# A change to a kernel

A Trainium2 kernel in raw Bass. Each change is traced through the code before it is run; then its result is given, and at the end why.

## The inputs

The reference program's inputs, by name, type and shape:

~~~text
L0_attn_hidden_states: float32 [32, 256, 128]
L0_attn_rel_pos: float32 [1]
L0_attn_Wq: float32 [128, 128]
L0_attn_Wk: float32 [128, 128]
L0_attn_Wv: float32 [128, 128]
L0_attn_Wo: float32 [128, 128]
L0_ffn_w_router: float32 [16, 128]
L0_ffn_gate_up_proj: float32 [16, 128, 512]
L0_ffn_down_proj: float32 [16, 256, 128]
L0_ffn_w_gate: float32 [256, 128]
L0_ffn_w_up: float32 [256, 128]
L0_ffn_w_down: float32 [128, 256]
L1_attn_Wq: float32 [128, 128]
L1_attn_bq: float32 [128]
L1_attn_Wk: float32 [128, 128]
L1_attn_bk: float32 [128]
L1_attn_Wv: float32 [128, 128]
L1_attn_bv: float32 [128]
L1_attn_Wo: float32 [128, 128]
L1_attn_bo: float32 [128]
L1_ffn_attention_mask: float32 [4, 1, 512, 512]
L1_ffn_position_ids: int32 [4, 512]
L1_ffn_router_w: float32 [128, 1]
L1_ffn_router_b: float32 [1]
L1_ffn_wq: float32 [128, 128]
L1_ffn_wk: float32 [128, 128]
L1_ffn_wv: float32 [128, 128]
L1_ffn_wo: float32 [128, 128]
L1_ffn_w1: float32 [128, 512]
L1_ffn_w2: float32 [512, 128]
L1_ffn_ln1: float32 [128]
L1_ffn_ln2: float32 [128]
~~~

## The kernel

This version passes the check below. Parts that the changes do not touch are left out, as marked.

~~~python
from contextlib import ExitStack
import numpy as np
import concourse.bass as bass
from concourse import mybir
F32 = mybir.dt.float32
BF16 = mybir.dt.bfloat16
I32 = mybir.dt.int32
U32 = mybir.dt.uint32
ALU = mybir.AluOpType
ACT = mybir.ActivationFunctionType
AX = mybir.AxisListType
P = 128
B, S, D = 32, 256, 128
TPS = S // P
NT = B * TPS
# ... lines 16 to 23 stand in the diff
NX = NT + NE
def after(engine, sem, count):
    if isinstance(count, int) and count <= 0:
        return
    engine.wait_ge(sem, count)
def after_apart(engine, sem, count, always):
    engine.wait_ge(*always)
    after(engine, sem, count)
def pipeline(engine, steps, n, first):
    def written(it):
        for step, lag in steps:
            if 0 <= it - lag < n:
                step(it - lag, (it - lag) % 2, (it - lag) // 2)
    for it in range(first):
        written(it)
    with engine.Fori(first // 2, n // 2) as k:
        for turn in range(2):
            for step, lag in steps:
                c = turn - lag
                step(k * 2 + c, c % 2, k + c // 2)
    for it in range(n, n + 1 + max(lag for _, lag in steps)):
        written(it)
FIRST = 8
X_PARTS = (1, 4, 8, B)
class Memory:
# ... lines 49 to 57 left out
    def sbuf(self, name, shape, dtype=F32):
        return self.ctx.enter_context(self.nc.sbuf_tensor(name, shape, dtype))
    def psum(self, name, shape, dtype=F32):
        return self.ctx.enter_context(self.nc.psum_tensor(name, shape, dtype))
    def sem(self, name):
        self.sems.append(self.nc.alloc_semaphore(name))
        return self.sems[-1]
def retention_phase(nc, w, keep):
    with Memory(nc) as m:
        x_sb, h2_all, h2T_all, logits_all = keep["x"], keep["h2"], keep["h2T"], keep["logits"]
        ident = keep["ident"]
# ... lines 69 to 116 stand in the diff
        qk_done = m.sem("r_qk_done")
        kv_done = m.sem("r_kv_done")
        qT_copied = m.sem("r_qT_copied")
# ... lines 120 to 127 stand in the diff
        score_done = m.sem("r_score_done")
        oT_sum = m.sem("r_oT_sum")
        oT_copied = m.sem("r_oT_copied")
        y_done = m.sem("r_y_done")
        x1_done = m.sem("r_x1_done")
        stats2_part = m.sem("r_stats2_part")
# ... lines 134 to 139 stand in the diff
        h2T_copied = m.sem("r_h2T_copied")
        h2T_kept = m.sem("r_h2T_kept")
        logits_sum = m.sem("r_logits_sum")
        logits_kept = m.sem("r_logits_kept")
# ... lines 144 to 151 stand in the diff
            for part, end in enumerate(X_PARTS):
# ... lines 153 to 192 stand in the diff
                    pool.wait_ge(prepared, PREPARED)
                nc.gpsimd.tensor_copy(h2_all[:, bass.ds(s * TPS, TPS), :], h2[:, p]).then_inc(h2_kept, 1)
            def keep_h2T(s, p, r):
# ... lines 196 to 205 stand in the diff
                if isinstance(s, int) and s < FIRST:
                    for part, end in enumerate(X_PARTS):
                        if s == (X_PARTS[part - 1] if part else 0) or s == FIRST - 1 and end > FIRST:
                            dve.wait_ge(x_loaded[part], 16)
# ... lines 210 to 230 stand in the diff
                nc.vector.tensor_tensor(k_tok[:, p], ps_kv[:, 0], k_decay[:], ALU.mult).then_inc(k_tok_done, 1)
# ... lines 232 to 300 stand in the diff
                after(act, logits_sum, s - 1)
                nc.scalar.copy(h2T[:, p], ps_tail[:, 0:S]).then_inc(h2T_copied, 1)
            def copy_logits(s, p, r):
# ... lines 304 to 328 stand in the diff
                ins.then_inc(kv_done, 1)
# ... lines 330 to 387 stand in the diff
    gap = i[None, :] - i[:, None]
    decay = np.where(gap >= 0, gamma[:, None, None] ** np.maximum(gap, 0), 0.0).transpose(1, 0, 2)
# ... lines 390 to 400 stand in the diff
    padded = np.zeros((groups, P // RPAD, RPAD, D), wo.dtype)
    padded[:, :, :size] = wo.reshape(groups, P // RPAD, size, D)
    return np.ascontiguousarray(padded.reshape(groups, P, D).transpose(1, 0, 2))
EB = EF // P
PAIR = 2
GATHER_SIZES = (2, 2, 2, 4, 4, 4, 4, 6, 6, 6, 6, 6, 6, 6)
GATHERS = [range(sum(GATHER_SIZES[:n]), sum(GATHER_SIZES[:n + 1])) for n in range(len(GATHER_SIZES))]
assert sum(GATHER_SIZES) == NT
def gather_tiles(nc, keep, n):
    for t in GATHERS[n]:
        nc.gpsimd.indirect_dma_start(keep["h2"][:, t, :], None, keep["sorted_out"],
                                     bass.IndirectOffsetOnAxis(ap=keep["slot"][:, t:t + 1], axis=0)
                                     ).then_inc(keep["gathered"][n], 16)
def mixture_phase(nc, w, keep):
    with Memory(nc) as m:
        x_sb, h2_all, h2T_all, logits = keep["x"], keep["h2"], keep["h2T"], keep["logits"]
        ident, w_up = keep["ident"], keep["expert_up"]
        sorted_in, sorted_out = keep["sorted_in"], keep["sorted_out"]
        before = m.sbuf("m_before", [P, P])
# ... lines 420 to 426 left out
        score = m.sbuf("m_score", [P, NT])
# ... lines 428 to 435 left out
        tiles = m.sbuf("m_tiles", [P, NE])
# ... lines 437 to 451 left out
        bank = [banks[:, i] for i in range(8)]
        loaded = m.sem("m_loaded")
# ... lines 454 to 460 left out
        score_done = m.sem("m_score_done")
# ... lines 462 to 481 left out
        LOADS = 5
        block = m.ctx.enter_context(nc.Block())
        @block.sync
        def _(sp):
            for to, name in ((before, "before"), (rank, "rank"), (tile_no, "tile_no"), (shared_up, "shared_up"),
                             (shared_down, "shared_down")):
                sp.dma_start(to[:], w[name]).then_inc(loaded, 16)
            sp.dma_start(w_down[:], w["ed"]).then_inc(down_loaded, 16)
            for name, to in keep["late"].items():
                sp.dma_start(to[:], w[name]).then_inc(late_loaded, 16)
# ... lines 492 to 505 left out
            sp.wait_ge(loaded, 16 * LOADS)
# ... lines 507 to 524 left out
        def _(dve):
# ... lines 526 to 534 left out
            dve.wait_ge(loaded, 16 * LOADS)
# ... lines 536 to 565 left out
            dve.wait_ge(score_done, 1)
            def scale(s, p, r):
                some = h2_all[:, bass.ds(s * TPS, TPS), :]
                nc.vector.tensor_tensor(some, some, score[:, bass.ds(s * TPS, TPS)].unsqueeze(2)
                                        .to_broadcast([P, TPS, D]), ALU.mult).then_inc(scaled, 1)
# ... lines 571 to 580 left out
            def gated(s, p, r):
                after(dve, gate_done, s + 1)
                after(dve, down_done, s - 1)
                nc.vector.tensor_tensor(hidden[:, p], gate[:, p], bank[2 + p].rearrange("p (f s) -> p f s", f=EB),
                                        ALU.mult).then_inc(hidden_done, 1)
            def add_shared(s, p, r):
                after(dve, down_done, s + 1)
                some = x_sb[:, bass.ds(s * TPS, TPS), :]
                nc.vector.tensor_tensor(some, some, bank[4 + p][:, 0:S].rearrange("p (t d) -> p t d", t=TPS),
                                        ALU.add).then_inc(shared_added, 1)
# ... lines 591 to 627 left out
        def _(pe):
# ... lines 629 to 665 left out
            def read_experts(use):
                def step(t, p, r):
                    _, experts[use] = nc.values_load_multi_w_load_instructions(
                        expert_i[0:1, bass.ds(t * PAIR, PAIR)], engines=[mybir.EngineType.PE], min_val=0, max_val=NE - 1)
# ... lines 670 to 701 left out
AH, AD = 16, D // 16
HALVES = 2
HH = AH // HALVES
PARTS = 3
# ... lines 706 to 708 left out
UNIT = 4
M_UNITS = AH // UNIT * TPS
PT_RING = 4
APAD = 32
AG = AH // 4
# ... lines 714 to 726 left out
def after_most(engine, sem, count, most):
    after(engine, sem, min(count, most) if isinstance(count, int) else count)
def attention_phase(nc, w, keep, out):
    with Memory(nc) as m:
        x_sb, given = keep["x"], keep["h2"]
        ident = keep["ident"]
        gathered = keep["gathered"]
        late = keep["late"]
        wq, wk, wv, wo = late["a_wq"], late["a_wk"], late["a_wv"], late["a_wo"]
        bq, bk, bv, bo, router = late["a_bq"], late["a_bk"], late["a_bv"], late["a_bo"], late["d_rw"]
        bq_scaled = m.sbuf("a_bq_scaled", [P, 1])
        ident_b = m.sbuf("a_ident_b", [P, P], BF16)
        zeros = m.sbuf("a_zeros", [P, 1])
# ... lines 740 to 743 left out
        mv = m.sbuf("a_mv", [P, 2, TPS, 2])
        ve = m.sbuf("a_ve", [P, TPS])
        rstd = m.sbuf("a_rstd", [P, 2, TPS])
        minus_mean = m.sbuf("a_minus_mean", [P, TPS])
        shift = m.sbuf("a_shift", [P, 2, TPS])
        h = m.sbuf("a_h", [P, 2, TPS, D])
        hT = m.sbuf("a_hT", [P, 2, S])
        qk = m.sbuf("a_qk", [P, 2, 2, S])
        rest = m.sbuf("a_rest", [P, 2, S])
        part = m.sbuf("a_part", [P, 2, 2, PARTS, S], BF16)
# ... lines 754 to 758 left out
        v_pad = m.sbuf("a_v_pad", [P, 2, TPS, AH, APAD])
# ... lines 760 to 767 left out
        oT = m.sbuf("a_oT", [P, 2, S])
# ... lines 769 to 787 left out
        stats_done = m.sem("a_stats_done")
        ve_done = m.sem("a_ve_done")
        rstd_done = m.sem("a_rstd_done")
        shift_done = m.sem("a_shift_done")
        h_done = m.sem("a_h_done")
        hT_done = m.sem("a_hT_done")
        hT_copied = m.sem("a_hT_copied")
        qk_done = m.sem("a_qk_done")
        qk_copied = m.sem("a_qk_copied")
        v_done = m.sem("a_v_done")
        v_copied = m.sem("a_v_copied")
# ... lines 799 to 818 left out
        oT_copied = m.sem("a_oT_copied")
# ... lines 820 to 837 left out
        def _(sp):
# ... lines 839 to 842 left out
            def store_parts(s, p, r):
                after(sp, part_step, 8 * (s + 1))
                for half in range(HALVES):
                    after(sp, filled[p][half], twice(8 * FILLS, r))
                    rows = slice(half * HH * AD, (half + 1) * HH * AD)
                    sp.dma_start(part_dram[p, half].rearrange("w a r s -> r (w a) s"),
                                 part[rows, p].rearrange("r w a s -> r (w a) s")).then_inc(part_stored[p][half], 16)
            def fill(half):
                def step(s, p, r):
                    after(sp, part_stored[p][half], 16 * (r + 1))
                    after(sp, e_filled, ((s - 2) * 4 + 2 * half + 2) * (M_UNITS // 8) * 2)
                    for a in range(PARTS):
                        sp.dma_start(q_stack[a * PARTS * AD:(a + 1) * PARTS * AD, p, half],
                                     part_dram[p, half, 0, a].rearrange("(d h) s -> d (h s)", d=AD).unsqueeze(0)
                                     .to_broadcast([PARTS, AD, HH * S])).then_inc(filled[p][half], 16)
                    sp.dma_start(k_stack[0:QK_ROWS, p, half],
                                 part_dram[p, half, 1].rearrange("b (d h) s -> (b d) (h s)", d=AD).unsqueeze(0)
                                 .to_broadcast([PARTS, PARTS * AD, HH * S])).then_inc(filled[p][half], 16)
                return step
            def store_max(half):
                def step(s, p, r):
                    after(sp, maxT_copied, HALVES * s + half + 1)
                    after(sp, max_in[p][half], 16 * r)
                    sp.dma_start(max_dram[p, half].rearrange("(c s) -> c s", s=S), max_T[:, half]
                                 ).then_inc(max_stored[p][half], 16)
                return step
            def fill_max(half):
                def step(s, p, r):
                    after(sp, max_stored[p][half], 16 * (r + 1))
                    sp.dma_start(q_stack[QK_ROWS:EXP_ROWS, p, half],
                                 max_dram[p, half].rearrange("(a n) -> a n", a=PARTS)).then_inc(max_in[p][half], 16)
# ... lines 874 to 922 left out
            def inv_std(s, p, r):
                inv_std_of(s, p, stats_done, mv, ve, minus_mean, ve_done, rstd, rstd_done, shift, shift_done, h_done)
# ... lines 925 to 941 left out
                def step(s, p, r):
                    after(pool, m_read, M_UNITS * s + (half + 1) * M_UNITS // 2)
                    after(pool, maxT_done, HALVES * (s - 1) + half + 1)
                    split(max_step, 8 * s + 4 * half, neg_max[:, p, half], max_rest[:], max_part[:, half, :, 0],
                          max_part[:, half, :, 1], max_part[:, half, :, 2], [P, TPS, HH])
# ... lines 947 to 989 left out
                def step(s, p, r):
                    after(dve, m_filled, M_UNITS * s + j + 1)
                    if j % 4 == 0:
                        after(dve, max_step, 8 * (s - 2) + 4 * half + 4)
                    nc.vector.tensor_reduce(neg_max[:, p, half, t, g * UNIT:(g + 1) * UNIT], slots[SLOT_OF["m", j]][:],
                                            AX.X, ALU.max, negate=True).then_inc(m_read, 1)
                return step
            def normalise(t):
                def step(s, p, r):
                    after(dve, otok_done, TPS * s + t + 1)
                    o = ps_misc[:].rearrange("p (h e) -> p h e", h=AH)
                    nc.vector.reciprocal(inv_sum[:, t], o[:, :, AD]).then_inc(inv_done, 1)
                    after(dve, inv_done, TPS * s + t + 1)
                    if t == 0:
                        after(dve, oT_done, s - 1)
                    nc.vector.tensor_tensor(o_tok[:, p, t], o[:, :, 0:AD],
                                            inv_sum[:, t].unsqueeze(2).to_broadcast([P, AH, AD]), ALU.mult
                                            ).then_inc(otok_copied, 1)
# ... lines 1008 to 1044 left out
            def norm(s, p, r):
                after(act, shift_done, s + 1)
                after(act, hT_done, s - 1)
                for t in range(TPS):
                    ins = nc.scalar.activation(h[:, p, t], x_sb[:, s * TPS + t, :], ACT.Identity,
                                               bias=shift[:, p, t:t + 1], scale=rstd[:, p, t:t + 1])
                ins.then_inc(h_done, 1)
# ... lines 1052 to 1057 left out
                def step(s, p, r):
                    after(act, maxT_done, HALVES * s + half + 1)
                    after(act, max_stored[1 - p][half], 16 * (r + p))
                    nc.scalar.copy(max_T[:, half], ps_misc[:].bitcast(BF16)[0:PARTS * HH, 0:S]).then_inc(maxT_copied, 1)
                return step
            def exponential(j):
                def step(s, p, r):
                    after(act, e_filled, M_UNITS * s + j + 1)
                    after(act, o_done, AG * s + j // 2 - 1)
                    nc.scalar.activation(pT[:, j % PT_RING], slots[SLOT_OF["e", j]][:], ACT.Exp).then_inc(e_read, 1)
                return step
            def copy_o(half):
                def step(s, p, r):
                    after(act, o_done, AG * s + 2 * half + 2)
                    after(act, otok_done, TPS * s)
                    nc.scalar.copy(oT_pad[:, 2 * half:2 * half + 2], ps_o[:]).then_inc(o_copied, 1)
# ... lines 1074 to 1103 left out
                def step(s, p, r):
                    if j % 4 == 0:
                        after(pe, filled[p][half], 16 * FILLS * (r + 1))
                    free_slot("m", j, s)
                    for q in range(UNIT):
                        head = g * UNIT + q
                        ins = nc.tensor.matmul(slots[SLOT_OF["m", j]][:, q],
                                               q_stack[0:QK_ROWS, p, half, head, t * P:(t + 1) * P],
                                               k_stack[0:QK_ROWS, p, half, head], start=True, stop=True)
                    ins.then_inc(m_filled, 1)
# ... lines 1114 to 1163 left out
                def step(s, p, r):
                    after(pe, max_step, 8 * s + 4 * half + 4)
                    misc_free(f"max{half}", s)
                    for t in range(TPS):
                        ins = nc.tensor.transpose(ps_misc[:].bitcast(BF16)[0:PARTS * HH, t * P:(t + 1) * P],
                                                  max_part[:, half, t].rearrange("p a h -> p (a h)"), ident_b[:])
                    ins.then_inc(maxT_done, 1)
                return step
            def by_token(t):
                def step(s, p, r):
                    if t == 0:
                        after(pe, o_copied, HALVES * (s + 1))
                    misc_free(f"token{t}", s)
                    for g in range(AG):
                        ins = nc.tensor.transpose(ps_misc[:, g * P:(g + 1) * P], oT_pad[:, g, t * P:(t + 1) * P],
                                                  ident[:])
                    ins.then_inc(otok_done, 1)
# ... lines 1181 to 1232 left out
def routed_phase(nc, w, keep, out):
    with Memory(nc) as m:
        work, w_tok = keep["h2"], keep["w_tok"]
        ident = keep["ident"]
# ... lines 1237 to 1248 left out
        rows = m.sbuf("d_rows", [P, G], I32)
# ... lines 1250 to 1274 left out
        rstd = m.sbuf("d_rstd", [P, G])
# ... lines 1276 to 1279 left out
        v_pad = m.sbuf("d_v_pad", [P, G, AH, APAD])
        qT = m.sbuf("d_qT", [P, G, P])
        kT = m.sbuf("d_kT", [P, G, P])
# ... lines 1283 to 1286 left out
        oT = m.sbuf("d_oT", [P, 2, AG, P])
        ps = m.psum("d_ps", [P, G, 512])
        loaded = m.sem("d_loaded")
# ... lines 1290 to 1306 left out
        rstd_done = m.sem("d_rstd_done")
# ... lines 1308 to 1311 left out
        v_copied = m.sem("d_v_copied")
# ... lines 1313 to 1317 left out
        score_done = m.sem("d_score_done")
# ... lines 1319 to 1327 left out
        oT_copied = m.sem("d_oT_copied")
        y_done = m.sem("d_y_done")
        x1_done = m.sem("d_x1_done")
# ... lines 1331 to 1393 left out
        def _(dve):
# ... lines 1395 to 1482 left out
            for half, gs in enumerate(halves):
                dve.wait_ge(score_done, (half + 1) * HG)
# ... lines 1485 to 1510 left out
            v.tensor_tensor(x1[:], h_sel[:], ps[:, :, 0:D], ALU.add).then_inc(x1_done, 1)
            dve.wait_ge(x1_done, 1)
# ... lines 1513 to 1515 left out
            dve.wait_ge(rstd_done, 3)
            v.tensor_tensor(square[:], x1[:], by_token(rstd), ALU.mult).then_inc(xn_done, 1)
            for gs in halves:
# ... lines 1519 to 1521 left out
                v.tensor_tensor(square[:, gs], xn[:, gs], x_sel[:, gs], ALU.add).then_inc(result_done, 1)
        @block.scalar
        def _(act):
            for g in range(G):
                act.wait_ge(xnT_done, g + 1)
                nc.scalar.activation(xnT[:, g], ps[:, g, 0:P], ACT.Copy, scale=t["d_ln1"][:]).then_inc(xnT_copied, 1)
            act.wait_ge(preset, 4)
            for g in range(G):
                act.wait_ge(qkv_done, g + 1)
                nc.scalar.copy(v_pad[:, g, :, 0:AD], ps[:, g, 2 * D:3 * D].rearrange("p (h e) -> p h e", h=AH)
                               ).then_inc(v_copied, 1)
# ... lines 1533 to 1537 left out
            for g in range(G):
                act.wait_ge(qkT_done, g + 1)
                nc.scalar.mul(qT[:, g], ps[:, g, 0:P], AD ** -0.5)
                nc.scalar.copy(kT[:, g], ps[:, g, P:2 * P]).then_inc(qkT_copied, 1)
            for g in range(G):
                act.wait_ge(maskT_done, g + 1)
                nc.scalar.copy(mask_T[:, g].rearrange("p c i -> p (c i)"), ps[:, g, 0:S]).then_inc(maskT_copied, 1)
            for g in range(G):
                act.wait_ge(mask_done, g + 1)
                nc.scalar.copy(mask[:, g], ps[:, g, 0:SEL]).then_inc(mask_read, 1)
# ... lines 1548 to 1551 left out
            for g in range(G):
                act.wait_ge(oT_done, g + 1)
                after(act, y_done, g - 1)
                nc.scalar.copy(oT[:, g % 2].rearrange("p a i -> p (a i)"), ps[:, g]).then_inc(oT_copied, 1)
            for g in range(G):
                act.wait_ge(xnT_done, G + g + 1)
                nc.scalar.activation(xnT[:, g], ps[:, g, 0:P], ACT.Copy, scale=t["d_ln2"][:]).then_inc(xnT_copied, 1)
# ... lines 1559 to 1564 left out
        def _(pe):
# ... lines 1566 to 1582 left out
            def transpose_xn(n, xn):
                pe.wait_ge(xn_done, n + 1)
                for g in range(G):
                    nc.tensor.transpose(ps[:, g, 0:P], xn[:, g], ident[:]).then_inc(xnT_done, 1)
# ... lines 1587 to 1611 left out
            for g in range(G):
# ... lines 1613 to 1617 left out
                ins.then_inc(score_done, 1)
            def transpose_and_output(g):
                pe.wait_ge(oT_copied, g + 1)
# ... lines 1621 to 1633 left out
            pe.wait_ge(x1_done, 1)
            transpose_xn(1, square)
            pe.wait_ge(loaded, 2 * 16)
# ... lines 1637 to 1647 left out
def constants4():
# ... lines 1649 to 1651 left out
    return {"d_own_head": f(p[:, None] // AD == np.arange(AH)), "d_row": f(b * S), "d_row_ids": f(np.minimum(b, IDS - 1) * S),
            "d_pick": f(np.arange(B)[:, None, None] == g[None, None, :] * GB + np.arange(GB)[None, :, None]),
            "d_real": f((p % SEL != SEL - 1)[:, None]), "d_column": f(p[:, None] + P * np.arange(TPS)),
            "d_inv": f(np.broadcast_to(1.0 / np.float32(10000.0) ** (np.arange(0, AD, 2, dtype=np.float32) / AD),
                                       (P, AD // 2)))}
def two_layers(nc, w, out):
    with Memory(nc) as m:
        internal = lambda name, rows: nc.dram_tensor(name, (rows, D), F32, kind="Internal").ap()
        keep = {"x": m.sbuf("x", [P, NT, D]), "h2": m.sbuf("h2", [P, NT, D]), "ident": m.sbuf("ident", [P, P]),
# ... lines 1661 to 1670 left out
def layouts(inputs):
    a0 = {k[8:]: v for k, v in inputs.items() if k.startswith("L0_attn_")}
    f0 = {k[7:]: v for k, v in inputs.items() if k.startswith("L0_ffn_")}
    a1 = {k[8:]: v for k, v in inputs.items() if k.startswith("L1_attn_")}
    f1 = {k[7:]: v for k, v in inputs.items() if k.startswith("L1_ffn_")}
# ... lines 1676 to 1682 stand in the diff
         "shared_down": f0["w_down"].T.reshape(EB, P, D).transpose(1, 0, 2),
         "a_wq": by_half(a1["Wq"].T), "a_wk": by_half(a1["Wk"].T), "a_wv": a1["Wv"].T, "a_wo": a1["Wo"].T,
         "a_bq": by_half(a1["bq"][None]).T, "a_bk": by_half(a1["bk"][None]).T,
         "a_bv": on_all(a1["bv"]).T, "a_bo": on_all(a1["bo"]),
         "d_rw": on_all(f1["router_w"][:, 0]), "d_rb": on_all(f1["router_b"]),
         "d_wqkv": np.concatenate([f1["wq"], f1["wk"], f1["wv"]], 1), "d_wo": pad_heads(f1["wo"], AD),
# ... lines 1689 to 1692 left out
    return {name: np.ascontiguousarray(a) for name, a in w.items()}
def kernel(**inputs):
# ... lines 1695 to 1698 left out
    for name, a in layouts({k: np.asarray(v) for k, v in inputs.items()}).items():
# ... lines 1700 to 1705 left out
~~~

## The check

Each version is built for the chip and then run in the instruction-level simulator with its race detector on. The run must end, and the outputs must be finite and agree with the reference within bounds. A version can fail by a data race, a semaphore race, a deadlock, NaN or inf, wrong values, a read of memory that it has not written, or a refusal by the build. The simulator fills memory that was never written with NaN and refuses most reads of bytes that still belong to an earlier tile.

## Change 1, to the kernel above

~~~diff
--- before.py
+++ after.py
@@ -16,8 +16,8 @@
 LN_EPS = 1e-5
 RH, RD = 8, D // 8
 RPAD = 32
-RG = RH * RPAD // P
-RQ = P // RPAD
+RT = P // RPAD
+PAR = RPAD // RD
 NE = 16
 EF = 256
 ZERO_DMA = 1024
@@ -69,48 +69,54 @@
         wq = m.sbuf("r_wq", [P, D])
         wk = m.sbuf("r_wk", [P, D])
         wv = m.sbuf("r_wv", [P, D])
-        wo = m.sbuf("r_wo", [P, RG, D])
+        wo = m.sbuf("r_wo", [P, D])
         router = m.sbuf("r_router", [P, NE])
         decay = m.sbuf("r_decay", [P, RH, P])
         q_decay = m.sbuf("r_q_decay", [P, P])
+        q_scale = m.sbuf("r_q_scale", [P, PAR])
         k_decay = m.sbuf("r_k_decay", [P, D])
-        own_head = m.sbuf("r_own_head", [P, RH, RPAD])
+        own_head = m.sbuf("r_own_head", [P, D])
         half = m.sbuf("r_half", [P, TPS])
         eps = m.sbuf("r_eps", [P, TPS])
+        zeros = m.sbuf("r_zeros", [P, TPS])
         stats = m.sbuf("r_stats", [P, 2, 2, TPS, 6])
         mv1 = m.sbuf("r_mv1", [P, 2, TPS, 2])
         mv2 = m.sbuf("r_mv2", [P, 2, TPS, 2])
         ve1 = m.sbuf("r_ve1", [P, TPS])
         ve2 = m.sbuf("r_ve2", [P, TPS])
+        minus_mean1 = m.sbuf("r_minus_mean1", [P, TPS])
+        minus_mean2 = m.sbuf("r_minus_mean2", [P, TPS])
         rstd1 = m.sbuf("r_rstd1", [P, 2, TPS])
         rstd2 = m.sbuf("r_rstd2", [P, 2, TPS])
+        shift1 = m.sbuf("r_shift1", [P, 2, TPS])
+        shift2 = m.sbuf("r_shift2", [P, 2, TPS])
         h = m.sbuf("r_h", [P, 2, TPS, D])
         hT = m.sbuf("r_hT", [P, 2, S])
-        qT = m.sbuf("r_qT", [P, 2, S])
+        qT = m.sbuf("r_qT", [P, 2, PAR, S])
         kT = m.sbuf("r_kT", [P, 2, S])
-        q_spread = m.sbuf("r_q_spread", [P, 2, RH, S])
-        v_pad = m.sbuf("r_v_pad", [P, 2, TPS, RH, RPAD])
+        v_pad = m.sbuf("r_v_pad", [P, 2, TPS, RT, PAR * PAR, RD])
         k_tok = m.sbuf("r_k_tok", [P, 2, D])
+        q_sum = m.sbuf("r_q_sum", [P, P])
         q_late = m.sbuf("r_q_late", [P, 2, P])
-        state = m.sbuf("r_state", [P, 2, RH, RPAD])
-        score = m.sbuf("r_score", [P, 2, TPS * RG, RQ, P])
-        oT = m.sbuf("r_oT", [P, 2, RG, S])
+        state = m.sbuf("r_state", [P, 2, D])
+        score = m.sbuf("r_score", [P, 2, RT, TPS, PAR, P])
+        oT = m.sbuf("r_oT", [P, 2, S])
         h2 = m.sbuf("r_h2", [P, 2, TPS, D])
         h2T = m.sbuf("r_h2T", [P, 2, S])
-        ps_hT = m.psum("ps_hT", [P, S])
+        ps_score = [m.psum(f"ps_score{j}", [P, TPS, PAR, P]) for j in range(RT)]
         ps_qk = m.psum("ps_qk", [P, 2, S])
-        ps_kv = m.psum("ps_kv", [P, 3, D])
-        ps_score = [m.psum(f"ps_score{i}", [P, RQ, P]) for i in range(2)]
-        ps_state = m.psum("ps_state", [P, RH * RPAD])
-        ps_oT = m.psum("ps_oT", [P, RG, S])
+        ps_kv = m.psum("ps_kv", [P, 4, D])
+        ps_turns = m.psum("ps_turns", [P, 2, S])
         ps_tail = m.psum("ps_tail", [P, 512])
         loaded = m.sem("r_loaded")
+        loaded_late = m.sem("r_loaded_late")
         x_loaded = [m.sem(f"r_x_loaded{i}") for i in range(len(X_PARTS))]
         zeroed = m.sem("r_zeroed")
         stats1_part = m.sem("r_stats1_part")
         stats1_done = m.sem("r_stats1_done")
         ve1_done = m.sem("r_ve1_done")
         rstd1_done = m.sem("r_rstd1_done")
+        shift1_done = m.sem("r_shift1_done")
         h_done = m.sem("r_h_done")
         hT_done = m.sem("r_hT_done")
         hT_copied = m.sem("r_hT_copied")
@@ -120,8 +126,8 @@
         kT_copied = m.sem("r_kT_copied")
         v_copied = m.sem("r_v_copied")
         k_tok_done = m.sem("r_k_tok_done")
+        q_sum_done = m.sem("r_q_sum_done")
         q_late_done = m.sem("r_q_late_done")
-        q_spread_done = [m.sem(f"r_q_spread_done{i}") for i in range(2)]
         state_sum = m.sem("r_state_sum")
         state_done = m.sem("r_state_done")
         score_sum = m.sem("r_score_sum")
@@ -134,6 +140,7 @@
         stats2_done = m.sem("r_stats2_done")
         ve2_done = m.sem("r_ve2_done")
         rstd2_done = m.sem("r_rstd2_done")
+        shift2_done = m.sem("r_shift2_done")
         h2_done = m.sem("r_h2_done")
         h2_kept = m.sem("r_h2_kept")
         h2T_done = m.sem("r_h2T_done")
@@ -144,8 +151,10 @@
         zero_rows = h2_all[:].rearrange("p t d -> p (t d)")[:, NT * D - ZERO_DMA:]
         PREPARED = 16 * (1 + NX * D // ZERO_DMA)
         prepared = m.sem("r_prepared")
-        LOADS = 10
-        UNITS = TPS * RG
+        FIRST_LOADS = ((ident, "ident"), (wq, "r_wq"), (wk, "r_wk"), (wv, "r_wv"), (q_scale, "q_scale"), (k_decay, "k_decay"))
+        LATE_LOADS = ((decay, "decay"), (own_head, "own_head"), (q_decay, "q_decay"), (wo, "r_wo"), (router, "router"))
+        LOADED, LOADED_LATE = 16 * len(FIRST_LOADS), 16 * len(LATE_LOADS)
+        v_own = lambda p, tiles: v_pad[:, p, tiles, :, 0:PAR * PAR:PAR * PAR - 1]
         block = m.ctx.enter_context(nc.Block())
         @block.sync
         def _(sp):
@@ -153,40 +162,37 @@
                 tiles = slice(TPS * X_PARTS[part - 1] if part else 0, TPS * end)
                 sp.dma_start(x_sb[:, tiles], w["x"][:, tiles]).then_inc(x_loaded[part], 16)
                 if part == 0:
-                    for to, name in ((wq, "r_wq"), (wk, "r_wk"), (wv, "r_wv"), (ident, "ident"), (k_decay, "k_decay"),
-                                     (q_decay, "q_decay"), (decay, "decay"), (own_head, "own_head"), (wo, "r_wo"),
-                                     (router, "router")):
+                    for to, name in FIRST_LOADS:
                         sp.dma_start(to[:], w[name]).then_inc(loaded, 16)
-            sp.wait_ge(zeroed, 5)
-            def spread_q(s, p, r):
-                after(sp, qT_copied, s + 1)
-                after(sp, score_sum, UNITS * (s - 1))
-                for head in range(RH):
-                    rows = slice(head * RD, (head + 1) * RD)
-                    sp.dma_start(q_spread[rows, p, head, :], qT[rows, p, :]).then_inc(q_spread_done[p], 16)
-            pipeline(sp, [(spread_q, 3)], B, FIRST)
-            sp.wait_ge(loaded, 16 * LOADS)
-            for done in q_spread_done:
-                sp.wait_ge(done, 16 * RH * B // 2)
+                if part == 1:
+                    for to, name in LATE_LOADS:
+                        sp.dma_start(to[:], w[name]).then_inc(loaded_late, 16)
+            sp.wait_ge(loaded, LOADED)
+            sp.wait_ge(loaded_late, LOADED_LATE)
         @block.gpsimd
         def _(pool):
-            nc.gpsimd.memset(zero_rows, 0.0).then_inc(zeroed, 1)
             nc.gpsimd.memset(half[:], -0.5).then_inc(zeroed, 1)
             nc.gpsimd.memset(eps[:], LN_EPS).then_inc(zeroed, 1)
-            nc.gpsimd.memset(v_pad[:], 0.0).then_inc(zeroed, 1)
-            nc.gpsimd.memset(q_spread[:], 0.0).then_inc(zeroed, 1)
-            pool.wait_ge(zeroed, 5)
-            def inv_std(s, p, mv, stats_done, ve, ve_done, rstd, done, used):
+            nc.gpsimd.memset(zeros[:], 0.0).then_inc(zeroed, 1)
+            pool.wait_ge(zeroed, 3)
+            def inv_std(s, p, mv, stats_done, ve, minus_mean, ve_done, rstd, rstd_done, shift, shift_done, used):
                 after(pool, stats_done, s + 1)
-                after(pool, done, s)
+                after(pool, rstd_done, s)
                 nc.gpsimd.tensor_tensor(ve[:], mv[:, p, :, 1], eps[:], ALU.add).then_inc(ve_done, 1)
-                after(pool, ve_done, s + 1)
+                after(pool, shift_done, s)
+                nc.gpsimd.tensor_tensor(minus_mean[:], zeros[:], mv[:, p, :, 0], ALU.subtract).then_inc(ve_done, 1)
+                after(pool, ve_done, 2 * (s + 1))
                 after(pool, used, s - 1)
-                nc.gpsimd.tensor_tensor(rstd[:, p], ve[:], half[:], ALU.pow).then_inc(done, 1)
+                nc.gpsimd.tensor_tensor(rstd[:, p], ve[:], half[:], ALU.pow).then_inc(rstd_done, 1)
+                after(pool, rstd_done, s + 1)
+                nc.gpsimd.tensor_tensor(shift[:, p], minus_mean[:], rstd[:, p], ALU.mult).then_inc(shift_done, 1)
             def inv_std1(s, p, r):
-                inv_std(s, p, mv1, stats1_done, ve1, ve1_done, rstd1, rstd1_done, h_done)
+                inv_std(s, p, mv1, stats1_done, ve1, minus_mean1, ve1_done, rstd1, rstd1_done, shift1, shift1_done, h_done)
+                if isinstance(s, int) and s == 0:
+                    nc.gpsimd.memset(v_pad[:], 0.0).then_inc(zeroed, 1)
+                    nc.gpsimd.memset(zero_rows, 0.0).then_inc(zeroed, 1)
             def inv_std2(s, p, r):
-                inv_std(s, p, mv2, stats2_done, ve2, ve2_done, rstd2, rstd2_done, h2_done)
+                inv_std(s, p, mv2, stats2_done, ve2, minus_mean2, ve2_done, rstd2, rstd2_done, shift2, shift2_done, h2_done)
             def keep_h2(s, p, r):
                 after(pool, h2_done, s + 1)
                 if isinstance(s, int) and s == B - ZERO_DMA // (TPS * D):
@@ -196,10 +202,15 @@
                 after(pool, h2T_copied, s + 1)
                 nc.gpsimd.tensor_copy(h2T_all[:, bass.ds(s * S, S)], h2T[:, p]).then_inc(h2T_kept, 1)
             def decay_q(s, p, r):
+                if isinstance(s, int) and s == 0:
+                    pool.wait_ge(loaded_late, LOADED_LATE)
                 after(pool, qT_copied, s + 1)
+                after(pool, q_late_done, s)
+                nc.gpsimd.tensor_tensor(q_sum[:], qT[:, p, 0, P:], qT[:, p, 1, P:], ALU.add).then_inc(q_sum_done, 1)
+                after(pool, q_sum_done, s + 1)
                 after(pool, oT_sum, s - 1)
-                nc.gpsimd.tensor_tensor(q_late[:, p], qT[:, p, P:], q_decay[:], ALU.mult).then_inc(q_late_done, 1)
-            pipeline(pool, [(keep_h2T, 6), (decay_q, 4), (inv_std1, 1), (inv_std2, 5), (keep_h2, 6)], B, FIRST)
+                nc.gpsimd.tensor_tensor(q_late[:, p], q_sum[:], q_decay[:], ALU.mult).then_inc(q_late_done, 1)
+            pipeline(pool, [(keep_h2, 6), (decay_q, 3), (inv_std1, 0), (keep_h2T, 6), (inv_std2, 4)], B, FIRST)
         @block.vector
         def _(dve):
             def stats1_of(s, p, r):
@@ -210,21 +221,15 @@
                 for t in range(TPS):
                     nc.vector.bn_stats(stats[:, 0, p, t], x_sb[:, s * TPS + t, :]).then_inc(stats1_part, 1)
             def settle1(s, p, r):
+                after(dve, shift1_done, s - 1)
                 after(dve, stats1_part, TPS * (s + 1))
             def moments1(s, p, r):
                 for t in range(TPS):
                     ins = nc.vector.bn_aggr(mv1[:, p, t], stats[:, 0, p, t])
                 ins.then_inc(stats1_done, 1)
-            def norm1(s, p, r):
-                after(dve, rstd1_done, s + 1)
-                after(dve, hT_done, s - 1)
-                for t in range(TPS):
-                    ins = nc.vector.tensor_scalar(h[:, p, t], x_sb[:, s * TPS + t, :], mv1[:, p, t, 0:1],
-                                                  rstd1[:, p, t:t + 1], ALU.subtract, ALU.mult)
-                ins.then_inc(h_done, 1)
-            def decayed(s, p, r):
+            def decayed_k(s, p, r):
                 if isinstance(s, int) and s == 0:
-                    dve.wait_ge(loaded, 16 * LOADS)
+                    dve.wait_ge(loaded, LOADED)
                 after(dve, kv_done, s + 1)
                 after(dve, v_copied, s + 1)
                 after(dve, state_sum, s - 1)
@@ -232,69 +237,81 @@
             def mask_state(s, p, r):
                 after(dve, state_sum, s + 1)
                 after(dve, oT_sum, s - 1)
-                nc.vector.tensor_tensor(state[:, p], ps_state[:].rearrange("p (h e) -> p h e", h=RH), own_head[:],
-                                        ALU.mult).then_inc(state_done, 1)
-            def decay_scores(s, p, r):
-                after(dve, oT_sum, s - 1)
-                for u in range(UNITS):
-                    after(dve, score_sum, UNITS * s + u + 1)
-                    g = u % RG
-                    nc.vector.tensor_tensor(score[:, p, u], ps_score[u % 2][:], decay[:, g * RQ:(g + 1) * RQ],
-                                            ALU.mult).then_inc(score_done, 1)
+                nc.vector.tensor_tensor(state[:, p], ps_kv[:, 3], own_head[:], ALU.mult).then_inc(state_done, 1)
+            def decay_scores(tile):
+                def step(s, p, r):
+                    if isinstance(s, int) and s == 0 and tile == 0:
+                        dve.wait_ge(loaded_late, LOADED_LATE)
+                    after(dve, score_sum, RT * s + tile + 1)
+                    if tile == 0:
+                        after(dve, oT_sum, s - 1)
+                    own = decay[:, tile * PAR:(tile + 1) * PAR].unsqueeze(1).to_broadcast([P, TPS, PAR, P])
+                    nc.vector.tensor_tensor(score[:, p, tile], ps_score[tile][:], own, ALU.mult).then_inc(score_done, 1)
+                return step
             def residual(s, p, r):
                 after(dve, y_done, s + 1)
                 tiles = x_sb[:, bass.ds(s * TPS, TPS), :]
                 nc.vector.tensor_tensor(tiles, tiles, ps_tail[:, 0:S].rearrange("p (t d) -> p t d", t=TPS),
                                         ALU.add).then_inc(x1_done, 1)
             def stats2_of(s, p, r):
-                after_apart(dve, x1_done, s + 1, (loaded, 16 * LOADS))
+                after_apart(dve, x1_done, s + 1, (loaded, LOADED))
                 for t in range(TPS):
                     nc.vector.bn_stats(stats[:, 1, p, t], x_sb[:, s * TPS + t, :]).then_inc(stats2_part, 1)
             def settle2(s, p, r):
+                after(dve, shift2_done, s - 1)
                 after(dve, stats2_part, TPS * (s + 1))
             def moments2(s, p, r):
                 for t in range(TPS):
                     ins = nc.vector.bn_aggr(mv2[:, p, t], stats[:, 1, p, t])
                 ins.then_inc(stats2_done, 1)
-            def norm2(s, p, r):
-                after(dve, rstd2_done, s + 1)
-                after(dve, h2T_done, s - 1)
-                after(dve, h2_kept, s - 1)
-                for t in range(TPS):
-                    ins = nc.vector.tensor_scalar(h2[:, p, t], x_sb[:, s * TPS + t, :], mv2[:, p, t, 0:1],
-                                                  rstd2[:, p, t:t + 1], ALU.subtract, ALU.mult)
-                ins.then_inc(h2_done, 1)
-            pipeline(dve, [(decayed, 3), (mask_state, 4), (decay_scores, 4), (residual, 5), (stats2_of, 5),
-                           (stats1_of, 0), (settle2, 5), (settle1, 0), (norm1, 1), (moments2, 5), (moments1, 0),
-                           (norm2, 5)], B, FIRST)
+            D_ = [(decay_scores(tile), 3) for tile in range(RT)]
+            pipeline(dve, [D_[0], D_[1], (mask_state, 3), D_[2], (stats1_of, 0), D_[3], (settle1, 0), (residual, 4),
+                           (moments1, 0), (stats2_of, 4), (settle2, 4), (decayed_k, 2), (moments2, 4)], B, FIRST)
         @block.scalar
         def _(act):
-            act.wait_ge(zeroed, 4)
             def prepare(s, p, r):
                 if isinstance(s, int) and s == FIRST - 2:
                     nc.scalar.dma_start(keep["expert_up"][:], w["eu"]).then_inc(prepared, 16)
                     sorted_rows = keep["sorted_in"].rearrange("(p r) d -> p (r d)", p=P)
                     for at in range(0, NX * D, ZERO_DMA):
                         nc.scalar.dma_start(sorted_rows[:, at:at + ZERO_DMA], zero_rows).then_inc(prepared, 16)
+            def norm(s, p, h, rstd, shift, done):
+                for t in range(TPS):
+                    ins = nc.scalar.activation(h[:, p, t], x_sb[:, s * TPS + t, :], ACT.Identity,
+                                               bias=shift[:, p, t:t + 1], scale=rstd[:, p, t:t + 1])
+                ins.then_inc(done, 1)
+            def norm1(s, p, r):
+                after(act, shift1_done, s + 1)
+                after(act, hT_done, s - 1)
+                norm(s, p, h, rstd1, shift1, h_done)
+            def norm2(s, p, r):
+                after(act, shift2_done, s + 1)
+                after(act, h2T_done, s - 1)
+                after(act, h2_kept, s - 1)
+                norm(s, p, h2, rstd2, shift2, h2_done)
             def copy_qkv(s, p, r):
+                if isinstance(s, int) and s == 0:
+                    act.wait_ge(loaded, LOADED)
+                    act.wait_ge(zeroed, 5)
                 after(act, qk_done, s + 1)
-                after(act, q_spread_done[p], 16 * RH * r)
                 after(act, q_late_done, s - 1)
-                nc.scalar.mul(qT[:, p], ps_qk[:, 0], RD ** -0.5).then_inc(qT_copied, 1)
-                after(act, score_sum, UNITS * (s - 1))
+                after(act, score_sum, RT * (s - 1))
                 nc.scalar.copy(kT[:, p], ps_qk[:, 1]).then_inc(kT_copied, 1)
+                for u in range(PAR):
+                    ins = nc.scalar.activation(qT[:, p, u], ps_qk[:, 0], ACT.Copy, scale=q_scale[:, u:u + 1])
+                ins.then_inc(qT_copied, 1)
                 after(act, kv_done, s + 1)
                 after(act, oT_sum, s - 1)
-                nc.scalar.copy(v_pad[:, p, :, :, 0:RD],
-                               ps_kv[:, 1:3].rearrange("p t (h e) -> p t h e", h=RH)).then_inc(v_copied, 1)
+                nc.scalar.copy(v_own(p, slice(0, TPS)).rearrange("p t j a e -> p (t j) a e"),
+                               ps_kv[:, 1:3].rearrange("p t (j a e) -> p (t j) a e", j=RT, a=PAR)).then_inc(v_copied, 1)
             def copy_oT(s, p, r):
                 after(act, oT_sum, s + 1)
                 after(act, y_done, s - 1)
-                nc.scalar.copy(oT[:, p], ps_oT[:]).then_inc(oT_copied, 1)
+                nc.scalar.copy(oT[:, p], ps_turns[:, 1]).then_inc(oT_copied, 1)
             def copy_hT(s, p, r):
                 after(act, hT_done, s + 1)
                 after(act, kv_done, s - 1)
-                nc.scalar.copy(hT[:, p], ps_hT[:]).then_inc(hT_copied, 1)
+                nc.scalar.copy(hT[:, p], ps_turns[:, 0]).then_inc(hT_copied, 1)
             def copy_h2T(s, p, r):
                 after(act, h2T_done, s + 1)
                 after(act, h2T_kept, s - 1)
@@ -304,25 +321,26 @@
                 after(act, logits_sum, s + 1)
                 nc.scalar.copy(logits_all[:, bass.ds(s * TPS, TPS), :],
                                ps_tail[:, 0:TPS * NE].rearrange("p (t e) -> p t e", t=TPS)).then_inc(logits_kept, 1)
-            pipeline(act, [(copy_qkv, 3), (prepare, 0), (copy_h2T, 6), (copy_oT, 5), (copy_logits, 6), (copy_hT, 2)], B, FIRST)
+            pipeline(act, [(norm1, 1), (copy_oT, 4), (copy_h2T, 6), (norm2, 5), (copy_hT, 1), (copy_qkv, 2),
+                           (copy_logits, 6), (prepare, 0)], B, FIRST)
             act.wait_ge(prepared, PREPARED)
         @block.tensor
         def _(pe):
-            pe.wait_ge(loaded, 16 * LOADS)
+            pe.wait_ge(loaded, LOADED)
             def transpose_h(s, p, r):
                 after(pe, h_done, s + 1)
                 after(pe, hT_copied, s)
-                for t in range(TPS):
-                    ins = nc.tensor.transpose(ps_hT[:, t * P:(t + 1) * P], h[:, p, t], ident[:])
+                after(pe, oT_copied, s - 2)
+                for t in range(TPS):
+                    ins = nc.tensor.transpose(ps_turns[:, 0, t * P:(t + 1) * P], h[:, p, t], ident[:])
                 ins.then_inc(hT_done, 1)
             def project(s, p, r):
                 after(pe, hT_copied, s + 1)
                 after(pe, qT_copied, s)
-                after(pe, kT_copied, s)
-                nc.tensor.matmul(ps_qk[:, 0], wq[:], hT[:, p], start=True, stop=True)
-                nc.tensor.matmul(ps_qk[:, 1], wk[:], hT[:, p], start=True, stop=True).then_inc(qk_done, 1)
-                after(pe, k_tok_done, s)
+                nc.tensor.matmul(ps_qk[:, 1], wk[:], hT[:, p], start=True, stop=True)
+                nc.tensor.matmul(ps_qk[:, 0], wq[:], hT[:, p], start=True, stop=True).then_inc(qk_done, 1)
                 after(pe, v_copied, s)
+                after(pe, state_done, s)
                 nc.tensor.matmul(ps_kv[:, 0], hT[:, p, 0:P], wk[:], start=True, stop=True)
                 for t in range(TPS):
                     ins = nc.tensor.matmul(ps_kv[:, 1 + t], hT[:, p, t * P:(t + 1) * P], wv[:], start=True, stop=True)
@@ -330,58 +348,59 @@
             def sum_state(s, p, r):
                 after(pe, k_tok_done, s + 1)
                 after(pe, v_copied, s + 1)
-                after(pe, state_done, s)
-                nc.tensor.matmul(ps_state[:], k_tok[:, p], v_pad[:, p, 0], start=True, stop=True).then_inc(state_sum, 1)
-            def scores(units):
-                def step(s, p, r):
-                    after(pe, kT_copied, s + 1)
-                    after(pe, q_spread_done[p], 16 * RH * (r + 1))
-                    for u in units:
-                        c, g = u // RG, u % RG
-                        after(pe, score_done, UNITS * s + u - 1)
-                        nc.tensor.matmul(ps_score[u % 2][:], kT[:, p, c * P:(c + 1) * P],
-                                         q_spread[:, p, g * RQ:(g + 1) * RQ, c * P:(c + 1) * P],
-                                         start=True, stop=True).then_inc(score_sum, 1)
-                return step
+                nc.tensor.matmul(ps_kv[:, 3], k_tok[:, p], v_own(p, 0), start=True, stop=True).then_inc(state_sum, 1)
+            def scores(s, p, r):
+                after(pe, kT_copied, s + 1)
+                after(pe, qT_copied, s + 1)
+                after(pe, score_done, RT * s)
+                for c in range(TPS):
+                    for tile in range(RT):
+                        rows = slice(tile * RPAD, (tile + 1) * RPAD)
+                        ins = nc.tensor.matmul(ps_score[tile][:, c], kT[rows, p, c * P:(c + 1) * P],
+                                               qT[rows, p, :, c * P:(c + 1) * P], start=True, stop=True)
+                        if c == TPS - 1:
+                            ins.then_inc(score_sum, 1)
             def sum_values(s, p, r):
                 after(pe, q_late_done, s + 1)
                 after(pe, state_done, s + 1)
-                after(pe, score_done, UNITS * (s + 1))
+                after(pe, score_done, RT * (s + 1))
                 after(pe, oT_copied, s)
-                last = P * (TPS - 1)
-                for g in range(RG):
-                    nc.tensor.matmul(ps_oT[:, g, last:], state[:, p, g * RQ:(g + 1) * RQ], q_late[:, p],
-                                     start=g == 0, stop=False, skip_group_check=True)
+                after_most(pe, hT_copied, s + 3, B)
+                nc.tensor.matmul(ps_turns[:, 1, P:], state[:, p], q_late[:, p], start=True, stop=False,
+                                 skip_group_check=True)
                 for c in range(TPS):
-                    for g in range(RG):
-                        for q in range(RQ):
-                            rows = slice(q * RPAD, (q + 1) * RPAD)
-                            ins = nc.tensor.matmul(ps_oT[rows, g, c * P:(c + 1) * P], v_pad[:, p, c, g * RQ + q],
-                                                   score[:, p, c * RG + g, q], start=False,
-                                                   stop=c == TPS - 1 and g == RG - 1, skip_group_check=True)
+                    for a in range(PAR):
+                        for tile in range(RT):
+                            rows = slice(tile * RPAD, (tile + 1) * RPAD)
+                            ins = nc.tensor.matmul(ps_turns[rows, 1, c * P:(c + 1) * P],
+                                                   v_pad[:, p, c, tile, a * PAR:(a + 1) * PAR],
+                                                   score[:, p, tile, c, a], start=False,
+                                                   stop=c == TPS - 1 and a == PAR - 1, skip_group_check=True)
                 ins.then_inc(oT_sum, 1)
             def output(s, p, r):
                 after(pe, oT_copied, s + 1)
-                after(pe, logits_kept, s)
-                for t in range(TPS):
-                    for g in range(RG):
-                        ins = nc.tensor.matmul(ps_tail[:, t * D:(t + 1) * D], oT[:, p, g, t * P:(t + 1) * P], wo[:, g],
-                                               start=g == 0, stop=g == RG - 1)
+                after(pe, h2T_copied, s - 1)
+                after(pe, logits_kept, s - 2)
+                for t in range(TPS):
+                    ins = nc.tensor.matmul(ps_tail[:, t * D:(t + 1) * D], oT[:, p, t * P:(t + 1) * P], wo[:],
+                                           start=True, stop=True)
                 ins.then_inc(y_done, 1)
             def transpose_h2(s, p, r):
                 after(pe, h2_done, s + 1)
-                after(pe, x1_done, s + 1)
+                after_most(pe, x1_done, s + 2, B)
+                after(pe, logits_kept, s)
                 for t in range(TPS):
                     ins = nc.tensor.transpose(ps_tail[:, t * P:(t + 1) * P], h2[:, p, t], ident[:])
                 ins.then_inc(h2T_done, 1)
             def route(s, p, r):
                 after(pe, h2T_copied, s + 1)
+                after_most(pe, x1_done, s + 3, B)
                 for t in range(TPS):
                     ins = nc.tensor.matmul(ps_tail[:, t * NE:(t + 1) * NE], h2T[:, p, t * P:(t + 1) * P], router[:],
                                            start=True, stop=True)
                 ins.then_inc(logits_sum, 1)
-            pipeline(pe, [(sum_state, 4), (transpose_h2, 6), (scores((0, 1)), 4), (route, 6), (scores((2, 3)), 4),
-                           (output, 5), (project, 2), (sum_values, 4), (transpose_h, 1)], B, FIRST)
+            pipeline(pe, [(sum_values, 4), (transpose_h2, 6), (scores, 3), (sum_state, 3), (transpose_h, 1), (output, 4),
+                           (project, 2), (route, 6)], B, FIRST)
 def constants():
     gamma = (1.0 - np.exp2(-5.0 - np.arange(RH))).astype(np.float32).astype(np.float64)
     i = np.arange(P)
@@ -390,11 +409,10 @@
     head = np.arange(D) // RD
     q_decay = gamma[head][:, None] ** (i[None, :] + 1)
     k_decay = gamma[head][None, :] ** (P - 1 - i[:, None])
-    own = np.zeros((P, RH, RPAD))
-    for c in range(D):
-        own[c, head[c], :RD] = 1.0
+    own = head[:, None] == head[None, :]
+    q_scale = (head[:, None] % PAR == np.arange(PAR)[None, :]) * RD ** -0.5
     f = lambda a: np.ascontiguousarray(a, dtype=np.float32)
-    return {"decay": f(decay), "q_decay": f(q_decay), "k_decay": f(k_decay), "own_head": f(own),
+    return {"decay": f(decay), "q_decay": f(q_decay), "k_decay": f(k_decay), "own_head": f(own), "q_scale": f(q_scale),
             "ident": f(np.eye(P))}
 def pad_heads(wo, size):
     groups = D // size * RPAD // P
@@ -1676,7 +1694,7 @@
     on_all = lambda v: np.broadcast_to(v[None], (P,) + v.shape)
     w = {**constants(), **constants2(), **constants4(),
          "x": a0["hidden_states"].reshape(NT, P, D).transpose(1, 0, 2),
-         "r_wq": a0["Wq"], "r_wk": a0["Wk"], "r_wv": a0["Wv"], "r_wo": pad_heads(a0["Wo"], RD),
+         "r_wq": a0["Wq"], "r_wk": a0["Wk"], "r_wv": a0["Wv"], "r_wo": a0["Wo"],
          "router": f0["w_router"].T, "eu": f0["gate_up_proj"].transpose(1, 0, 2),
          "ed": f0["down_proj"].reshape(NE, EB, P, D).transpose(2, 0, 1, 3),
          "shared_up": np.stack([f0["w_gate"].T, f0["w_up"].T], 1).reshape(P, 2, EB, P),
~~~

### Trace

1. Hunks in order.
 - Constants: `RG`, `RQ` go; `RT` = 4, `PAR` = 2.
 - Buffers: two-slot masked `qT`, re-laid `v_pad`, `state`, `score`, `oT`; `q_sum`, `zeros`, `minus_mean*`, `shift*` added. PSUM becomes four `ps_score`, `ps_qk`, four-part `ps_kv`, `ps_turns`, `ps_tail`.
 - Semaphores: `loaded_late`, `shift1_done`, `shift2_done`, `q_sum_done` added; `q_spread_done` removed.
 - Loads are split; the `spread_q` DMAs go.
 - Pool: `inv_std` also makes shifts, two memsets move, `decay_q` adds the halves.
 - Vector: norms leave, score decay goes by tile. Scalar: norms arrive, copies change. Tensor: row-tiled scores, new sharing of banks.
 - Host: `own`, `q_scale`, unpadded `r_wo`.

2. Space. `ps_score[j]` is 2·2·128·4 = 2048 B, one bank each. `ps_qk`, `ps_kv` (4·128·4), `ps_turns` and `ps_tail` are 2048 B each. That is exactly 8 banks. SBUF loses `q_spread` (16 KiB), while `score` stays at 16 KiB. Space closes.

3. Are the row-tiled scores legal? Operands `kT[rows, p, ...]` and `qT[rows, p, :, ...]` start at partitions 0, 32, 64, 96, with K = 32, M = 128, N = 256. The Trainium skill's TensorE page admits these row starts, and its PSUM page forbids different row tiles in one bank at once. Row tile j writes only `ps_score[j]`, so the four concurrent tiles use four banks. The increments at `c == TPS - 1` give 4 per s, and the same page has matmuls complete in program order. Vector waits for `RT * s + tile + 1`: 1 to 4 for s=0, 125 to 128 for s=31. Reuse waits for `score_done, RT * s`.

4. Values. `q_scale` keeps channels with `head % PAR == u`, so tile j, slot u gives head 2j+u, which matches `decay[:, tile * PAR:...]`. `v_own` takes slots 0 and 3 of four. For a=0 the weights are slots 0,1 (value, zero); for a=1 they are 2,3 (zero, value). Output channel is 32j + 16a + e, natural head order, and `wo` is now unpadded. The state is key channel by value channel under a same-head mask, multiplied by summed q times `q_decay`. The algebra agrees. The merge `(t j)` has strides 256 = 4·64, so it is a single step. The matmul read of `v_own(p, 0)` has three free dimensions.

5. Who writes the zero slots of `v_pad`? The memset in `inv_std1(0)` is the fourth `zeroed` increment and `zero_rows` the fifth. Scalar waits for 5 in `copy_qkv(0)` at trip 2, before its v copy and before `prepare` at trip 6. `half`, `eps` and `zeros` are covered by `pool.wait_ge(zeroed, 3)`. `keep_h2` at s=28 still waits for `PREPARED` before overwriting the zero rows.

6. Does tensor read `wo` before it lands? It waits only for `loaded`. `output(0)` follows `oT_copied`, then `oT_sum`, then `score_done`, and vector waited for `loaded_late` before its first decay. `own_head` is read after that wait on the same queue, and pool waits itself for `q_decay`. `router` comes later still. Closed by transitive order.

7. `ps_turns` holds hT and oT in one bank. At trip it, `sum_values(it-4)` follows transposes through `transpose_h(it-2)` = s+2, and it waits for `hT_copied, s + 3`. `transpose_h(it-1)` follows `sum_values(it-4)` = s-3, and it waits for `oT_copied, s - 2`. At trip 4: 3 copies. Middle trip 16, s=12: 15 copies. At trip 33: `min(32, 32)`. Scalar reads never meet a write.

8. Accumulation bits in that bank. The state matmul with `start=True` covers all four quadrants and clears the bank's bits. Columns 128+ are then set and accumulate. Columns 0 to 127 are clear, so a=0 overwrites and a=1 adds. No other start falls in between on the tensor queue. Clearing bits does not alter hT data, already copied by then.

9. `ps_kv`. `project(s)` waits for `v_copied, s` and `state_done, s`; the latter implies `state_sum` s and hence `k_tok_done` s, so the dropped wait survives. `decayed_k` waits for `v_copied`, which keeps vector off scalar's read. `sum_state` waits for both `k_tok_done` and `v_copied`. `mask_state` is finished before the next projection writes.

10. `ps_qk`. The wait on `kT_copied` is gone from `project`. Scalar now copies kT first and qT last, and the skill calls that queue strict FIFO, so `qT_copied` covers both. `scores` waits for both before reading. The buffers reuse behind `q_late_done, s - 1` and `score_sum, RT * (s - 1)`.

11. `ps_tail`. `output(s)` follows `transpose_h2(s-2)` (waits `h2T_copied, s - 1`) and `route(s-3)` (waits `logits_kept, s - 2`). The residual read of s-1 is covered because `transpose_h2(s-2)` waits for `x1_done` = s. But is `output(1)`, trip 5, covered when no `transpose_h2` has run? Earlier in trip 5, `sum_state(2)` waits for `k_tok_done` 3. `decayed_k(2)` sits after `residual(0)` on vector's trip 4, so the read is over. At trip 6, `transpose_h2(0)` waits for `x1_done` 2. `route(s)` waits for s+3, clamped to 32, covering `output(s+2)`. Closed, though by queue position at trip 5.

12. Pool and norms. `ve_done` rises by 2 per s and the wait is `2 * (s + 1)`. `ve` reuse waits for `rstd_done, s`; `minus_mean` for `shift_done, s`. `mv` is rewritten only after `shift1_done, s - 1`, which covers the readers of s-2. `rstd` and `shift` slots wait for `used, s - 1`. The norm is x·rstd − mean·rstd, with `shift_done` implying `rstd`. `q_sum` is single, guarded by `q_late_done, s` and read after `q_sum_done, s + 1`.

13. Is there a cycle? At trip it, `sum_values(it-4)` needs only trip it-1 work. Scalar's `norm1(it-1)` needs pool's previous trip; `copy_oT(it-4)` follows `sum_values`. `transpose_h(it-1)` needs those two. `output` needs `copy_h2T(it-6)`, third on scalar and fed by the earlier `transpose_h2`. `project` needs `mask_state(it-3)`, reached after the first two decays, whose scores came earlier on tensor. `copy_qkv` follows `project` and needs `decay_q(it-4)` of an earlier trip. `residual(it-4)` needs only `output`, and frees `route`. `inv_std1(it)` needs `moments1(it)` behind that residual; nothing before it needs a later pool step. Drain counts are clamped, while loop counts peak at s+3 = 30. No cycle appears.

14. Other operands: `activation` Copy with an AP scale also stands in the routed phase, and `after_most` is a module function defined before the call. Pool touches no PSUM. No fault was found. The riskiest access is the write of `output(1)` into `ps_tail`, closed by `after(pe, k_tok_done, s + 1)` in `sum_state(2)`; next is the shared `ps_turns` bank, closed by the `s + 3` and `s - 2` waits. The forecast is a pass, with remaining doubt in dense implied ordering and left-out lines.

Verdict before the run: it passes the check (chance of passing: 86 in 100).

### Result

The version passed the check. It also gave the right result on a Trainium2 chip.

## Why change 1 passed

A near version failed with a data race:

~~~text
PsumBankConflict: PSUM bank conflict (core 0): Activation READ(ps_kv) and the earlier DVE READ(ps_kv) both use PSUM bank 5, partitions 0-31, and nothing orders them: the earlier instruction is DVE instruction #13 and engine Activation is only synchronized with DVE instructions through #8.
Prior Instruction I-451 : DVE TensorTensor wait:S[r_kv_done]>=1 out=[dt.float32@r_k_tok_set:[[256, 128], [1, 128]]] in=[dt.float32@ps_kv_set:[[512, 128], [1, 128]], dt.float32@r_k_decay_set:[[128, 128], [1, 128]]] op=AluOpType.mult  update:S[r_k_tok_done]++1
[cut]
~~~

From that version to this one:

~~~diff
--- before.py
+++ after.py
@@ -232,4 +232,5 @@
                     dve.wait_ge(loaded, LOADED)
                 after(dve, kv_done, s + 1)
+                after(dve, v_copied, s + 1)
                 after(dve, state_sum, s - 1)
                 nc.vector.tensor_tensor(k_tok[:, p], ps_kv[:, 0], k_decay[:], ALU.mult).then_inc(k_tok_done, 1)
~~~

The near version broke in the `ps_kv` bank. `project` releases two readers with one `kv_done` increment: the vector engine reads `ps_kv[:, 0]` in `decayed_k`, and the scalar engine reads `ps_kv[:, 1:3]` in `copy_qkv`. The columns are disjoint, but the bank and its partitions are shared.

The line `after(dve, v_copied, s + 1)` makes the vector read follow the scalar read. The near version lacks it. Its message names an Activation read and a DVE read of `ps_kv` in bank 5. I-451 waits only for `r_kv_done` and writes `r_k_tok`, so it is `decayed_k`. The Activation read is likely the `ps_kv[:, 1:3]` copy, since the cut message does not print it.

The deciding rule is in the message and in the Trainium skill's PSUM page: two engines may not be unordered in one bank and quadrant, even when both only read. The page measured the scalar and vector read pair as an error on trn2.

The next round is ordered too. `project` waits for `v_copied, s` and `state_done, s`, and the latter follows `state_sum`, which follows `k_tok_done`. `sum_state` waits for both readers before it writes `ps_kv[:, 3]`.

The trace in hindsight. The forecast was right. Step 9 decided it: "`decayed_k` waits for `v_copied`, which keeps vector off scalar's read" is exactly the order that the near version lost. Step 14 ranked `output(1)` on `ps_tail` as riskiest; its closing argument recounts correctly, but the only failure shown lies on `ps_kv`.

The pass settles, for the simulator, the doubts about implied order on `ps_turns` and `ps_tail` and about a cycle. The right result on a chip supports the row-tiled scores and the scalar `Copy` with a per-partition scale. Step 14 closed that last operand only by its other use in the routed phase.

To carry over. When one matmul group's semaphore releases readers on both the vector and scalar engines, check that a further wait orders the two reads if their tensors share a PSUM bank and quadrant, even where the columns are disjoint.
